# A change to a kernel

A Trainium2 kernel in raw Bass. Each change is traced through the code before it is run; then its result is given, and at the end why.

## The inputs

From the reference program:

~~~python
kernel_name = 'mk_dlrm_tower_d1_rec_r8_4e91fe'
~~~

The reference program's inputs, by name, type and shape:

~~~text
dense_ctx: float32 [512, 16]
ids: int32 [512, 39]
tbl_0: float32 [125000, 16]
tbl_1: float32 [1250, 16]
tbl_2: float32 [1000, 16]
tbl_3: float32 [1000, 16]
tbl_4: float32 [1250, 16]
tbl_5: float32 [12500, 16]
tbl_6: float32 [12500, 16]
tbl_7: float32 [1250, 16]
tbl_8: float32 [1000, 16]
tbl_9: float32 [1250, 16]
tbl_10: float32 [1000, 16]
tbl_11: float32 [1000, 16]
tbl_12: float32 [1000, 16]
tbl_13: float32 [12500, 16]
tbl_14: float32 [12500, 16]
tbl_15: float32 [1000, 16]
tbl_16: float32 [1000, 16]
tbl_17: float32 [1250, 16]
tbl_18: float32 [12500, 16]
tbl_19: float32 [125000, 16]
tbl_20: float32 [1250, 16]
tbl_21: float32 [1250, 16]
tbl_22: float32 [12500, 16]
tbl_23: float32 [12500, 16]
tbl_24: float32 [125000, 16]
tbl_25: float32 [1000, 16]
tbl_26: float32 [1000, 16]
tbl_27: float32 [1250, 16]
tbl_28: float32 [12500, 16]
tbl_29: float32 [125000, 16]
tbl_30: float32 [1250, 16]
tbl_31: float32 [1250, 16]
tbl_32: float32 [12500, 16]
tbl_33: float32 [125000, 16]
tbl_34: float32 [125000, 16]
tbl_35: float32 [12500, 16]
tbl_36: float32 [125000, 16]
tbl_37: float32 [125000, 16]
tbl_38: float32 [1000, 16]
W_top1: float32 [400, 512]
b_top1: float32 [512]
W_top2: float32 [512, 256]
b_top2: float32 [256]
W_top3: float32 [256, 1]
L0_rec_w0: float32 [1521, 128]
L0_rec_w1: float32 [4992, 128]
L0_rec_w2: float32 [4992, 128]
L0_rec_b0: float32 [128]
L0_rec_b1: float32 [128]
L0_rec_b2: float32 [128]
~~~

## The kernel

This version passes the check below. Parts that the changes do not touch are left out, as marked.

~~~python
from contextlib import ExitStack
import concourse.bass as bass
from concourse import mybir
ALU = mybir.AluOpType
ACT = mybir.ActivationFunctionType
F32 = mybir.dt.float32
I32 = mybir.dt.int32
AX_X = mybir.AxisListType.X
P = 128
BATCH = 512
FIELDS = 39
EMB = 16
UNITS = 128
LAYERS = 3
TILE_B = 32
TILES = BATCH // TILE_B
N = TILE_B * EMB
H = N // 2
GROUP = P // TILE_B
GROUPS = -(-FIELDS // GROUP)
LAST_GROUP = FIELDS - GROUP * (GROUPS - 1)
# ... lines 22 to 38 stand in the diff
    return out
CHUNKS = chunks()
NCH = len(CHUNKS)
XB_ROW = [sum(n for _, _, n in CHUNKS[:c]) for c in range(NCH + 1)]
FIRST_P = PLAIN_IN.index(0)
LAST_P = NCH - 1 - PLAIN_IN[::-1].index(0)
NP = PAIRS // 2
STEPS = 2 * NCH
RING = 14
RING_AT = [0, 3, 6, 10, 0, 3, 7, 11, 0, 4, 8, 11, 0, 3, 7, 11, 0, 4, 8, 0, 4, 10]
def ring_back(s):
    n = CHUNKS[s % NCH][2]
    for d in range(1, STEPS + 1):
        r = (s - d) % STEPS
        if RING_AT[r] < RING_AT[s] + n and RING_AT[s] < RING_AT[r] + CHUNKS[r % NCH][2]:
# ... lines 54 to 63 stand in the diff
def build(nc, ids_in, base_in, masks_in, table, xt, xq, dense_t, w0a, w0b, w1, w2, b0, b1, b2,
          wt1, bt1, wt2, bt2, wt3, out):
    ctx = ExitStack()
    with ctx:
        def sb(name, shape, dt=F32):
            return ctx.enter_context(nc.sbuf_tensor(name, shape, dt))
        def pb(name):
            return ctx.enter_context(nc.psum_tensor(name, [P, N], F32))
        def sem(name):
            return ctx.enter_context(nc.semaphore(name))
# ... lines 74 to 80 stand in the diff
        x3 = sb("x3", [WIDE, N])
        xr = sb("xr", [WIDE, STEPS0, N])
        xb = sb("xb", [P, FIELDS, N])
        z = sb("z", [P, RING, N])
        sums = sb("sums", [P, SUM_SLOTS, 3, 2, H])
        w0_sb = sb("w0_sb", [WIDE, STEPS0, UNITS])
        w_sb = [None, sb("w1_sb", [P, FIELDS, UNITS]), sb("w2_sb", [P, FIELDS, UNITS])]
        s_sb = [None, sb("s1_sb", [P, 3, PAIRS, UNITS // 2]), sb("s2_sb", [P, 3, PAIRS, UNITS // 2])]
        bias = sb("bias", [P, LAYERS])
        ones = sb("ones", [P, UNITS // 2])
        traw0 = sb("traw0", [P, N])
        raw12 = sb("raw12", [P, N])
        sq = sb("sq", [P, 2, N])
        v = sb("v", [P, N])
        cross = sb("cross", [P, N])
        ssum = sb("ssum", [P, LAYERS, TILE_B])
        inv = sb("inv", [P, LAYERS, TILE_B])
        rnorm = sb("rnorm", [P, LAYERS, TILE_B])
        feat = sb("feat", [P, TILES + LAYERS - 1, LAYERS, TILE_B])
        bt1_sb = sb("bt1_sb", [P, TOP1 // P])
        bt2_sb = sb("bt2_sb", [P, TOP2 // P])
        wt3_sb = sb("wt3_sb", [P, TOP2 // P])
# ... lines 103 to 109 stand in the diff
        acc0 = pb("acc0")
        acc = [None, pb("acc1"), pb("acc2")]
        mix_ps = pb("mix_ps")
        p7_ps = pb("p7_ps")
        t_ps = [pb("t0_ps"), pb("t1_ps")]
        nrm_ps = pb("nrm_ps")
        nrm, root, prod, half, dsum = (
# ... lines 117 to 125 stand in the diff
        w_loaded = [None, sem("w1_loaded"), sem("w2_loaded")]
        bias_loaded, small_loaded = sem("bias_loaded"), sem("small_loaded")
        w0_ready = sem("w0_ready")
        s_step = [None, sem("s1_step"), sem("s2_step")]
        ones_ready, pads_ready = sem("ones_ready"), sem("pads_ready")
        x3_loaded, x3_copied = sem("x3_loaded"), sem("x3_copied")
        xr_loaded = [sem(f"xr_loaded{g}") for g in range(len(LOADS0))]
        xb_loaded = [sem(f"xb_loaded{c}") for c in range(NCH)]
        z0_ready = sem("z0_ready")
        z_ready, z_used = sem("z_ready"), sem("z_used")
        sums_ready = sem("sums_ready")
        acc0_ready = sem("acc0_ready")
        cross_ready, p1_ready, u2_ready = sem("cross_ready"), sem("p1_ready"), sem("u2_ready")
        v_step, v_used = sem("v_step"), sem("v_used")
        scaled_ready = sem("scaled_ready")
        t1_ready, t0_ready = sem("t1_ready"), sem("t0_ready")
# ... lines 142 to 147 stand in the diff
        h1_acc, h1_ready = sem("h1_acc"), sem("h1_ready")
        h2_acc, h2_ready = sem("h2_acc"), sem("h2_ready")
        y_acc, y_ready, y_written = sem("y_acc"), sem("y_ready"), sem("y_written")
        def at_first(i):
            return isinstance(i, int) and i == 0
        def chunks_to(i, k, c):
            return STEPS * i + (k - 1) * NCH + c + 1
        def mix_no(i, k):
# ... lines 156 to 166 stand in the diff
                        pool.wait_ge(xt_written, 64 * i)
                        pool.wait_ge(mixed_ready, i)
                    nc.gpsimd.tensor_tensor(rows_of[:, :], ids_sb[:, bass.ts(i, GROUPS)], base_sb[:, :],
                                            ALU.add).then_inc(rows_ready, 1)
                    pool.wait_ge(rows_ready, i + 1)
                    pool.sem_inc(rows_seen, 1)
                for g in groups:
# ... lines 174 to 188 stand in the diff
                                        ALU.add).then_inc(mixed_ready, 1)
            def pair_sums(i, k, c):
                p = CHUNKS[c][1]
                at = RING_AT[(k - 1) * NCH + c]
                n = (k - 1) * NP + p
                b11, t3 = z[:, at:at + 2, N1], z[:, at:at + 2, N2]
                b2 = z[:, at + 2:at + 4, :].rearrange("p r (h n) -> p h r n", h=2)
                t2, t41 = sums[:, n % SUM_SLOTS, 0, :, :], sums[:, n % SUM_SLOTS, 1:3, :, :]
                pool.wait_ge(z_ready, chunks_to(i, k, c))
                before = [(kk, cc) for kk in (1, 2) for cc in range(NCH) if CHUNKS[cc][0] == "P"]
# ... lines 199 to 201 left out
                elif not at_first(i):
                    pool.wait_ge(z_used, chunks_to(i - 1, kk, cc))
                done = 2 * (2 * NP * i + n)
                nc.gpsimd.tensor_tensor(t2, t3, b11, ALU.add).then_inc(sums_ready, 1)
                pool.wait_ge(sums_ready, done + 1)
                t2_twice = t2.rearrange("p (a r) n -> p a r n", a=1).broadcast_to([P, 2, 2, H])
                nc.gpsimd.tensor_tensor(t41, b2, t2_twice, ALU.subtract).then_inc(sums_ready, 1)
            def tile(i, mix=True, gathers=True, last=False):
                for k in (1, 2):
                    for c in range(NCH):
# ... lines 212 to 218 left out
                        if k == 2 and c == LAST_P and gathers:
                            gather(i + 2, range(5, GROUPS))
                        if k == 2 and c == FIRST_P + 1 and last:
                            nc.gpsimd.memset(xb[:, 3:5, :], 0.0).then_inc(pads_ready, 1)
            gather(0, range(GROUPS))
            mix_rows(0)
            gather(1, range(GROUPS))
            tile(0)
            with pool.Fori(1, TILES - 2) as i:
                tile(i)
            tile(TILES - 2, gathers=False)
            tile(TILES - 1, mix=False, gathers=False, last=True)
        @block.sync
# ... lines 232 to 268 stand in the diff
                             bass.AP(src.tensor, src.offset, [[0, P], [1, rows * N]])).then_inc(xb_loaded[c], 16)
            def load_chunk(i, c):
                t, d, rows = CHUNKS[c]
                plain = xt[bass.ds(i, 1), :, :].rearrange("a m n -> (a m) n")
                mix = xq[bass.ds(i, 1), :, :].rearrange("a m n -> (a m) n")
                if t == "D":
                    load_rows(c, plain, d, rows, XB_ROW[c])
                else:
                    load_rows(c, mix, 2 * d, 2, XB_ROW[c])
                    load_rows(c, plain, pair_fields(d)[0][1], 2, XB_ROW[c] + 2)
# ... lines 279 to 285 stand in the diff
            sp.dma_start(w_sb[2][:, :, :], w2.rearrange("(m h) o -> h m o", h=P)).then_inc(w_loaded[2], 16)
            write_rows(1)
            write_mixed(1)
            sp.wait_ge(xt_written, 128)
            sp.wait_ge(acc0_ready, 1)
            load_layer0(1)
            def load_fields(i):
                sp.wait_ge(xq_written, 16 * (i + 1))
                for c in range(NCH):
                    sp.wait_ge(z_ready, chunks_to(i - 1, 2, c))
                    load_chunk(i, c)
            with sp.Fori(1, TILES - 1) as i:
# ... lines 298 to 300 left out
                sp.wait_ge(xt_written, 64 * (i + 2))
                sp.wait_ge(acc0_ready, i + 1)
                load_layer0(i + 1)
            load_fields(TILES - 1)
            sp.wait_ge(z_ready, chunks_to(TILES - 1, 2, 0))
            sp.dma_start(wt1_sb, wt1[0:LAYERS * P, :].rearrange("(k p) o -> p k o", p=P)
                         ).then_inc(small_loaded, 16)
# ... lines 308 to 315 stand in the diff
        @block.scalar
        def _(act):
            for k, b in enumerate((b0, b1, b2)):
                act.dma_start(bias[:, k:k + 1], b.rearrange("(p a) -> p a", a=1)).then_inc(bias_loaded, 16)
            act.wait_ge(ones_ready, 1)
# ... lines 321 to 329 stand in the diff
                          allow_slow_non_contiguous=True).then_inc(small_loaded, 16)
            act.dma_start(wt3_sb[:, :], wt3.rearrange("(k p) a -> p (k a)", p=P),
                          allow_slow_non_contiguous=True).then_inc(small_loaded, 16)
            def evacuate0(i):
                act.wait_ge(acc0_ready, i + 1)
                if not at_first(i):
                    act.wait_ge(t0_ready, i)
                    act.wait_ge(feat_ready, i)
                nc.scalar.activation(sq[:, 0, :], acc0[:, :], ACT.Square, bias=bias[:, 0:1]).then_inc(sq_ready[0], 1)
# ... lines 339 to 345 stand in the diff
                n = mix_no(i, k)
                act.wait_ge(z_used, chunks_to(i, k, LAST_P))
                if not (at_first(i) and k == 1):
                    act.wait_ge(v_step, 5 * n)
                    act.wait_ge(v_used, n)
                nc.scalar.copy(cross[RIGHT, N2], mix_ps[LEFT, N2]).then_inc(cross_ready, 1)
                nc.scalar.copy(p7_ps[RIGHT, N2], mix_ps[LEFT, N1]).then_inc(cross_ready, 1)
                act.wait_ge(v_step, 5 * n + 2)
                nc.scalar.copy(cross[LEFT, N1], cross[RIGHT, N2]).then_inc(u2_ready, 1)
                nc.scalar.copy(v[LEFT, N1], mix_ps[RIGHT, N1]).then_inc(p1_ready, 1)
            def evacuate1(i, last=False):
                act.wait_ge(v_used, mix_no(i, 1) + 1)
                if not last:
                    act.wait_ge(z0_ready, len(LOADS0) * (i + 2))
                nc.scalar.copy(t_ps[1][:, :], raw12[:, :]).then_inc(t1_ready, 1)
                if not at_first(i):
                    act.wait_ge(ssum_ready[2], i)
                nc.scalar.activation(sq[:, 1, :], raw12[:, :], ACT.Square).then_inc(sq_ready[1], 1)
            def evacuate2(i):
                act.wait_ge(scaled_ready, i + 1)
                act.wait_ge(ssum_ready[1], i + 1)
                nc.scalar.activation(sq[:, 1, :], raw12[:, :], ACT.Square, bias=bias[:, 2:3]).then_inc(sq_ready[2], 1)
                nc.scalar.activation(raw12[:, :], raw12[:, :], ACT.Identity,
                                     bias=bias[:, 2:3]).then_inc(raw_ready[2], 1)
            def square_root(event, k0, k1):
                act.wait_ge(nrm_ready, event + 1)
                nc.scalar.activation(root[:, k0:k1, :], nrm[:, k0:k1, :], ACT.Sqrt).then_inc(root_ready, 1)
            def tile(i, first=False, last=False):
                if not first:
# ... lines 375 to 382 left out
                square_root(i + 1, *layers_of(first, last))
            evacuate0(0)
            square_root(0, 0, 1)
            tile(0, first=True)
            with act.Fori(1, TILES - 1) as i:
                tile(i)
            tile(TILES - 1, last=True)
# ... lines 390 to 396 stand in the diff
                                     bias=bt1_sb[:, j:j + 1]).then_inc(h1_ready, 1)
            for j in range(TOP2 // P):
                act.wait_ge(h2_acc, j + 1)
                nc.scalar.activation(h2[:, j, :], t_ps[j][:, :], ACT.Relu,
                                     bias=bt2_sb[:, j:j + 1]).then_inc(h2_ready, 1)
            act.wait_ge(y_acc, 1)
            nc.scalar.copy(y_sb, nrm_ps[0:1, :]).then_inc(y_ready, 1)
        @block.vector
        def _(dve):
            def over_d(x):
# ... lines 407 to 435 stand in the diff
                        xr[0:n, k0:k1, :], ALU.mult).then_inc(z0_ready, 1)
            def products(i, k, c):
                s = (k - 1) * NCH + c
                (kind, _, n), at = CHUNKS[c], RING_AT[s]
                if c == 0:
# ... lines 441 to 444 left out
                if back <= s:
                    dve.wait_ge(z_used, STEPS * i + s - back + 1)
                elif not at_first(i):
                    dve.wait_ge(z_used, STEPS * (i - 1) + s - back + 1 + STEPS)
                nc.vector.tensor_tensor(
                    z[:, at:at + n, :],
                    t_ps[k - 1][:, :].rearrange("p (a n) -> p a n", a=1).broadcast_to([P, n, N]),
                    xb[:, XB_ROW[c]:XB_ROW[c] + n, :], ALU.mult).then_inc(z_ready, 1)
            def shared_sums(i, k):
                n = mix_no(i, k)
                dve.wait_ge(cross_ready, 2 * n + 1)
                nc.vector.tensor_tensor(cross[RIGHT, N2], cross[RIGHT, N2], mix_ps[RIGHT, N1],
                                        ALU.add).then_inc(v_step, 1)
                dve.wait_ge(v_step, 5 * n + 1)
                nc.vector.tensor_tensor(cross[RIGHT, N2], cross[RIGHT, N2], mix_ps[RIGHT, N2],
                                        ALU.add).then_inc(v_step, 1)
                dve.wait_ge(v_step, 5 * n + 2)
                dve.wait_ge(cross_ready, 2 * n + 2)
                nc.vector.tensor_tensor(v[RIGHT, N1], cross[RIGHT, N2], p7_ps[RIGHT, N1], ALU.add).then_inc(v_step, 1)
                dve.wait_ge(v_step, 5 * n + 3)
                nc.vector.tensor_tensor(v[RIGHT, N2], v[RIGHT, N1], p7_ps[RIGHT, N2], ALU.add).then_inc(v_step, 1)
                dve.wait_ge(u2_ready, n + 1)
                nc.vector.tensor_tensor(v[LEFT, N2], cross[LEFT, N1], mix_ps[LEFT, N1], ALU.add).then_inc(v_step, 1)
            def add_shared(i, k):
                n = mix_no(i, k)
                dve.wait_ge(z_used, chunks_to(i, k, NCH - 1))
                dve.wait_ge(v_step, 5 * n + 5)
                dve.wait_ge(p1_ready, n + 1)
                if k == 1:
                    nc.vector.scalar_tensor_tensor(raw12[:, :], acc[1][:, :], bias[:, 1:2], v[:, :],
                                                   ALU.add, ALU.add).then_inc(v_used, 1)
                else:
                    nc.vector.tensor_tensor(acc[2][:, :], acc[2][:, :], v[:, :], ALU.add).then_inc(v_used, 1)
                    dve.wait_ge(v_used, n + 1)
                    nc.vector.tensor_tensor(by_sample(raw12[:, :]), by_sample(acc[2][:, :]),
                                            over_d(rnorm[:, 1, :]), ALU.mult).then_inc(scaled_ready, 1)
# ... lines 481 to 492 stand in the diff
                nc.vector.tensor_tensor(prod[:, k0:k1, :], nrm[:, k0:k1, :], inv[:, k0:k1, :],
                                        ALU.mult).then_inc(norm_step, 1)
                dve.wait_ge(norm_step, 4 * event + 2)
                nc.vector.scalar_tensor_tensor(half[:, k0:k1, :], prod[:, k0:k1, :], -0.5, inv[:, k0:k1, :],
                                               ALU.mult, ALU.mult).then_inc(norm_step, 1)
                dve.wait_ge(norm_step, 4 * event + 3)
                nc.vector.scalar_tensor_tensor(rnorm[:, k0:k1, :], half[:, k0:k1, :], 1.5, inv[:, k0:k1, :],
                                               ALU.add, ALU.mult).then_inc(norm_step, 1)
                dve.wait_ge(norm_step, 4 * event + 4)
                cols = feat[:, bass.ds(event, 1), :, :].rearrange("p a k b -> p (a k) b")
                nc.vector.tensor_tensor(cols[:, k0:k1, :], dsum[:, k0:k1, :], rnorm[:, k0:k1, :],
                                        ALU.mult).then_inc(feat_ready, 1)
            def scale0(i):
                nc.vector.scalar_tensor_tensor(by_sample(t_ps[0][:, :]), by_sample(acc0[:, :]), bias[:, 0:1],
                                               over_d(rnorm[:, 0, :]), ALU.add, ALU.mult).then_inc(t0_ready, 1)
            def tile(i, first=False, last=False):
                for c in range(NCH):
                    products(i, 1, c)
                    if c == 2 and not first:
                        shared_sums(i - 1, 2)
                    if c == 5 and not first:
# ... lines 514 to 525 stand in the diff
                    products(i, 2, c)
                    if c == 4:
                        norm_sums(1, i)
                    if c == 6 and not last:
                        norm_sums(0, i + 1)
                    if c == 10:
                        normalize(i + 1, *layers_of(first, last))
                        if not last:
# ... lines 534 to 544 stand in the diff
            scale0(0)
            tile(0, first=True)
            with dve.Fori(1, TILES - 1) as i:
                tile(i)
            tile(TILES - 1, last=True)
            shared_sums(TILES - 1, 2)
            add_shared(TILES - 1, 2)
            norm_sums(2, TILES - 1)
            normalize(TILES + 1, 2, 3)
        @block.tensor
        def _(pe):
            def layer0(i):
                if not at_first(i):
                    pe.wait_ge(raw_ready[0], i)
                    pe.wait_ge(t0_ready, i)
                for g, (k0, k1) in enumerate(LOADS0):
                    pe.wait_ge(z0_ready, len(LOADS0) * i + g + 1)
                    for k in range(k0, k1):
                        n = WIDE if k < STEPS0 - 1 else NARROW
                        for o in (LEFT, RIGHT):
                            last = nc.tensor.matmul(acc0[o, :], w0_sb[0:n, k, o], xr[0:n, k, :],
                                                    start=(k == 0), stop=(k == STEPS0 - 1))
                last.then_inc(acc0_ready, 1)
            def direct(i, k, c):
                _, field, n = CHUNKS[c]
                at = RING_AT[(k - 1) * NCH + c]
                for r in range(n):
                    for o in (LEFT, RIGHT):
                        last = nc.tensor.matmul(acc[k][o, :], w_sb[k][:, field + r, o], z[:, at + r, :],
                                                start=(c == 0 and r == 0), stop=(c == NCH - 1 and r == n - 1),
                                                skip_group_check=True)
                last.then_inc(z_used, 1)
            def pairs(i, k, c):
                p = CHUNKS[c][1]
                at = RING_AT[(k - 1) * NCH + c]
                n = (k - 1) * NP + p
                slot = n % SUM_SLOTS
                first, final = c == FIRST_P, c == LAST_P
# ... lines 583 to 585 left out
                for r, (a, b) in enumerate(pair_fields(p)):
                    s4 = s_sb[k][:, 2, 2 * p + r, :]
                    block(acc[k], LEFT, N1, w_sb[k][:, b, LEFT], z[:, at + 2 + r, N1])
                    block(mix_ps, RIGHT, N1, w_sb[k][:, a, LEFT], z[:, at + r, N1], first and r == 0, final and r == 1)
                    block(acc[k], LEFT, N2, s4, z[:, at + 2 + r, N2])
                    block(p7_ps, RIGHT, N1, w_sb[k][:, a, RIGHT], z[:, at + r, N2], first and r == 0, final and r == 1)
                done = 2 * (2 * NP * i + n)
                pe.wait_ge(sums_ready, done + 1)
                block(mix_ps, LEFT, N2, s_sb[k][:, 1, 2 * p, :], sums[:, slot, 0, 0, :], first, final)
                block(mix_ps, RIGHT, N2, s_sb[k][:, 1, 2 * p + 1, :], sums[:, slot, 0, 1, :], False, final)
                pe.wait_ge(sums_ready, done + 2)
                for r, (a, b) in enumerate(pair_fields(p)):
                    block(mix_ps, LEFT, N1, s_sb[k][:, 0, 2 * p + r, :], sums[:, slot, 2, r, :], False, final and r == 1)
                    last = block(acc[k], RIGHT, N1, w_sb[k][:, b, RIGHT], sums[:, slot, 1, r, :])
                last.then_inc(z_used, 1)
            def layer(i, k, chunks, first=False):
                for c in chunks:
                    if c == 0 and not at_first(i):
                        if k == 1:
                            pe.wait_ge(v_used, mix_no(i - 1, 1) + 1)
# ... lines 606 to 612 stand in the diff
                    pe.wait_ge(z_ready, chunks_to(i, k, c))
                    if CHUNKS[c][0] == "D":
                        direct(i, k, c)
                    else:
                        pairs(i, k, c)
            def add_partitions(event, k0, k1):
                for k in range(k0, k1):
                    pe.wait_ge(ssum_ready[k], event - k + 1)
                if not at_first(event):
                    pe.wait_ge(feat_ready, event)
                for o in (LEFT, RIGHT):
                    last = nc.tensor.matmul(nrm_ps[o, k0 * TILE_B:k1 * TILE_B], ones[:, :],
                                            ssum[:, k0:k1, :].rearrange("p k b -> p (k b)"),
                                            start=True, stop=True)
                last.then_inc(nrm_ready, 1)
            def tile(i, first=False, last=False):
                layer(i, 1, range(NCH), first)
                if not last:
                    layer0(i + 1)
# ... lines 632 to 638 stand in the diff
            tile(0, first=True)
# ... lines 640 to 646 stand in the diff
            for j in range(TOP1 // P):
                o = slice(j * P, (j + 1) * P)
                if j == 2:
                    pe.wait_ge(v_step, 5 * mix_no(TILES, 1))
                    pe.wait_ge(p1_ready, mix_no(TILES, 1))
                    add_partitions(TILES + 1, 2, 3)
# ... lines 653 to 659 stand in the diff
                nc.tensor.matmul(h1_ps[j][:, :], wt1_sb[:, LAYERS - 1, o], feat[:, LAYERS - 1:LAYERS - 1 + TILES, LAYERS - 1, :],
                                 start=False, stop=True).then_inc(h1_acc, 1)
            for k in range(TOP1 // P):
                pe.wait_ge(h1_ready, k + 1)
                for j in range(TOP2 // P):
                    last = nc.tensor.matmul(t_ps[j][:, :], wt2_sb[:, k, j * P:(j + 1) * P], h1[:, k, :],
                                            start=(k == 0), stop=(k == TOP1 // P - 1))
                    if k == TOP1 // P - 1:
# ... lines 668 to 673 left out
def kernel(**inputs):
    import numpy as np
# ... lines 676 to 678 left out
    a = {name: np.ascontiguousarray(v) for name, v in inputs.items()}
    tables = [a[f"tbl_{f}"] for f in range(FIELDS)]
    vocab = [t.shape[0] for t in tables]
    starts = np.concatenate([[0], np.cumsum(vocab)])[:FIELDS]
    ids = np.zeros((BATCH, GROUPS * GROUP), np.int32)
    ids[:, :FIELDS] = a["ids"]
    ids = ids.reshape(TILES, TILE_B, GROUPS, GROUP).transpose(3, 1, 0, 2).reshape(P, TILES * GROUPS)
    base = np.zeros(GROUPS * GROUP, np.int32)
    base[:FIELDS] = starts
    base = np.repeat(base.reshape(GROUPS, GROUP).T, TILE_B, axis=0)
    w0 = a["L0_rec_w0"].reshape(FIELDS, FIELDS, UNITS)
    w0a, w0b = (np.zeros((WIDE, STEPS0, UNITS), np.float32) for _ in range(2))
    h = np.arange(FIELDS)
# ... lines 692 to 701 stand in the diff
        "w1": a["L0_rec_w1"], "w2": a["L0_rec_w2"], "b0": a["L0_rec_b0"], "b1": a["L0_rec_b1"],
        "b2": a["L0_rec_b2"], "wt1": a["W_top1"], "bt1": a["b_top1"], "wt2": a["W_top2"], "bt2": a["b_top2"],
        "wt3": a["W_top3"],
    }
    nc = bacc.Bacc("TRN2", target_bir_lowering=False, num_devices=1, dynamic_dma_scratch_size=4096)
    t = {n: nc.dram_tensor(f"in_{n}", v.shape, mb.dt.from_np(v.dtype), kind="ExternalInput").ap()
         for n, v in ins.items()}
    xt = nc.dram_tensor("xt", [TILES, XT_ROWS, N], mb.dt.float32, kind="Internal").ap()
    xq = nc.dram_tensor("xq", [TILES, PAIRS, N], mb.dt.float32, kind="Internal").ap()
    out = nc.dram_tensor("out_y", [BATCH, 1], mb.dt.float32, kind="ExternalOutput").ap()
    build(nc, t["ids"], t["base"], t["masks"], t["table"], xt, xq, t["dense_t"], t["w0a"], t["w0b"], t["w1"], t["w2"],
          t["b0"], t["b1"], t["b2"], t["wt1"], t["bt1"], t["wt2"], t["bt2"], t["wt3"], out)
    r = run(nc, [{f"in_{n}": v for n, v in ins.items()}], core_ids=[0])
    return r.results[0]["out_y"]
~~~

## The check

Each version is built for the chip and then run in the instruction-level simulator with its race detector on. The run must end, and the outputs must be finite and agree with the reference within bounds. A version can fail by a data race, a semaphore race, a deadlock, NaN or inf, wrong values, a read of memory that it has not written, or a refusal by the build. The simulator fills memory that was never written with NaN and refuses most reads of bytes that still belong to an earlier tile.

## Change 1, to the kernel above

~~~diff
--- before.py
+++ after.py
@@ -22,17 +22,16 @@
 SHIFTS = FIELDS // 2 + 1
 PER_STEP = 3
 STEPS0 = -(-SHIFTS // PER_STEP)
-SHIFT_OF = [[PER_STEP * k + j + 1 for j in range(PER_STEP)] for k in range(STEPS0 - 1)] + [[SHIFTS - 1, 0]]
+SHIFT_OF = [[k + STEPS0 * j for j in range(PER_STEP) if k + STEPS0 * j < SHIFTS] for k in range(STEPS0)]
 WIDE = PER_STEP * FIELDS
-NARROW = 2 * FIELDS
+NARROW = len(SHIFT_OF[-1]) * FIELDS
 XT_ROWS = FIELDS + SHIFTS - 1
 LOADS0 = [(0, 2), (2, 4), (4, 6), (6, 7)]
 PAIR_GROUPS = 3
-PAIRED = 2 * GROUP * PAIR_GROUPS
-PAIRS = PAIRED // 2
+PAIRS = GROUP * PAIR_GROUPS
 PLAIN_IN = [3, 3, 0, 0, 3, 0, 0, 3, 0, 0, 3]
 def chunks():
-    out, field, p = [], PAIRED, 0
+    out, field, p = [], 2 * PAIRS, 0
     for n in PLAIN_IN:
         out.append(("D", field, n) if n else ("P", p, 4))
         field, p = field + n, p + (not n)
@@ -54,10 +53,12 @@
             return d
 RING_BACK = [ring_back(s) for s in range(STEPS)]
 SUM_SLOTS = 2
+QUADS = [q for q in ((0, PAIRS // GROUP, GROUP), (PAIRS // GROUP, 1, PAIRS % GROUP)) if q[2]]
 LEFT, RIGHT = slice(0, UNITS // 2), slice(UNITS // 2, UNITS)
 N1, N2 = slice(0, H), slice(H, N)
 TOP1, TOP2 = 512, 256
 DENSE = 16
+DENSE_AT = 32
 def pair_fields(p):
     q, j = p // 2, 2 * (p % 2)
     return [(2 * GROUP * q + j + r, 2 * GROUP * q + GROUP + j + r) for r in range(2)]
@@ -74,7 +75,7 @@
         ids_sb = sb("ids_sb", [P, TILES * GROUPS], I32)
         base_sb = sb("base_sb", [P, GROUPS], I32)
         rows_of = sb("rows_of", [P, GROUPS], I32)
-        masks = sb("masks", [P, 2, PAIR_GROUPS, EMB])
+        masks = sb("masks", [P, 2])
         gathered = sb("gathered", [P, GROUPS, EMB])
         masked = sb("masked", [P, PAIR_GROUPS, EMB])
         mixed = sb("mixed", [P, PAIR_GROUPS, EMB])
@@ -103,7 +104,7 @@
         warm = sb("warm", [P, 1])
         w0m = z[0:WIDE, 0:2, :].rearrange("p a n -> p (a n)")[:, 0:STEPS0 * UNITS].rearrange(
             "p (k o) -> p k o", k=STEPS0)
-        wt1_sb, wt1d_sb, dense_sb = xb[:, 0:3, :], xb[:, 3, :], xb[:, 4, :]
+        wt1_sb, wt1d_sb, dense_sb = xb[:, 0:3, :], xb[:, 3, 0:P], xb[:, 4, :]
         wt2_sb = xb[:, 5:7, :].rearrange("p a n -> p (a n)").rearrange("p (k o) -> p k o", o=TOP2)
         h1, h2 = z[:, 0:4, :], z[:, 4:6, :]
         y_sb = traw0[0:1, :]
@@ -117,9 +118,9 @@
             nrm_ps[:, r * LAYERS * TILE_B:(r + 1) * LAYERS * TILE_B].rearrange("p (k b) -> p k b", k=LAYERS)
             for r in range(5))
         h1_ps = [acc0, acc[1], mix_ps, p7_ps]
-        ids_loaded = sem("ids_loaded")
+        ids_loaded, masks_loaded = sem("ids_loaded"), sem("masks_loaded")
         rows_ready, rows_seen = sem("rows_ready"), sem("rows_seen")
-        rows_gathered = sem("rows_gathered")
+        rows_gathered, last_gathered = sem("rows_gathered"), sem("last_gathered")
         mixed_step, mixed_ready = sem("mixed_step"), sem("mixed_ready")
         xt_written, xq_written = sem("xt_written"), sem("xq_written")
         w0a_loaded, w0b_loaded = sem("w0a_loaded"), sem("w0b_loaded")
@@ -142,6 +143,7 @@
         sq_ready = [sem(f"sq_ready{k}") for k in range(LAYERS)]
         raw_ready = [sem("raw_ready0"), None, sem("raw_ready2")]
         ssum_ready = [sem(f"ssum_ready{k}") for k in range(LAYERS)]
+        dsum_ready = [sem(f"dsum_ready{k}") for k in range(LAYERS)]
         nrm_ready, root_ready = sem("nrm_ready"), sem("root_ready")
         norm_step = sem("norm_step")
         feat_ready = sem("feat_ready")
@@ -156,11 +158,22 @@
             return 2 * i + k - 1
         def layers_of(first=False, last=False):
             return (1 if last else 0), (2 if first else 3)
+        def load_x(engine, i):
+            blk = xt[bass.ds(i, 1), :, :].rearrange("a m n -> (a m) n")
+            src = bass.AP(blk.tensor, blk.offset, [[0, PER_STEP], [N, FIELDS], [1, N]])
+            engine.dma_start(x3[:, :], src).then_inc(x3_loaded, 16)
+        def load_shifted(engine, i, g):
+            k0, k1 = LOADS0[g]
+            shifts = len(SHIFT_OF[k1 - 1])
+            blk = xt[bass.ds(i, 1), :, :].rearrange("a m n -> (a m) n")
+            src = bass.AP(blk.tensor, blk.offset + k0 * N, [[STEPS0 * N, shifts], [N, FIELDS], [1, (k1 - k0) * N]])
+            engine.dma_start(xr[0:shifts * FIELDS, k0:k1, :].rearrange("p k n -> p (k n)"),
+                             src).then_inc(xr_loaded[g], 16)
         block = ctx.enter_context(nc.Block())
         @block.gpsimd
         def _(pool):
             nc.gpsimd.memset(ones[:, :], 1.0).then_inc(ones_ready, 1)
-            pool.wait_ge(ids_loaded, 48)
+            pool.wait_ge(ids_loaded, 32)
             def gather(i, groups):
                 if groups[0] == 0:
                     if not at_first(i):
@@ -174,15 +187,20 @@
                     n = P if g < GROUPS - 1 else LAST_GROUP * TILE_B
                     nc.gpsimd.indirect_dma_start(
                         gathered[0:n, g, :], None, table[:, :],
-                        bass.IndirectOffsetOnAxis(rows_of[0:n, g:g + 1], 0)).then_inc(rows_gathered, 16)
+                        bass.IndirectOffsetOnAxis(rows_of[0:n, g:g + 1], 0)
+                        ).then_inc(rows_gathered if g < GROUPS - 1 else last_gathered, 16)
+            def over_row(x):
+                return x.rearrange("p (a b) -> p a b", a=1).broadcast_to([P, PAIR_GROUPS, EMB])
             def mix_rows(i):
                 both = gathered[:, 0:2 * PAIR_GROUPS, :].rearrange("p (q s) d -> p q s d", s=2)
-                pool.wait_ge(rows_gathered, 16 * GROUPS * (i + 1))
-                if not at_first(i):
+                pool.wait_ge(rows_gathered, 16 * (GROUPS - 1) * (i + 1))
+                if at_first(i):
+                    pool.wait_ge(masks_loaded, 16)
+                else:
                     pool.wait_ge(xq_written, 16 * i)
-                nc.gpsimd.tensor_tensor(masked[:, :, :], both[:, :, 1, :], masks[:, 1, :, :],
+                nc.gpsimd.tensor_tensor(masked[:, :, :], both[:, :, 1, :], over_row(masks[:, 1:2]),
                                         ALU.mult).then_inc(mixed_step, 1)
-                nc.gpsimd.tensor_tensor(mixed[:, :, :], both[:, :, 0, :], masks[:, 0, :, :],
+                nc.gpsimd.tensor_tensor(mixed[:, :, :], both[:, :, 0, :], over_row(masks[:, 0:1]),
                                         ALU.mult).then_inc(mixed_step, 1)
                 pool.wait_ge(mixed_step, 2 * i + 2)
                 nc.gpsimd.tensor_tensor(mixed[:, :, :], mixed[:, :, :], masked[:, :, :],
@@ -232,37 +250,31 @@
         def _(sp):
             sp.dma_start(ids_sb[:, :], ids_in).then_inc(ids_loaded, 16)
             sp.dma_start(base_sb[:, :], base_in).then_inc(ids_loaded, 16)
-            sp.dma_start(masks[:, :, :, :], masks_in).then_inc(ids_loaded, 16)
+            sp.dma_start(masks[:, :], masks_in).then_inc(masks_loaded, 16)
             sp.dma_start(w0m, w0b).then_inc(w0b_loaded, 16)
             sp.dma_start(w0_sb[:, :, :], w0a).then_inc(w0a_loaded, 16)
             sp.dma_start(w_sb[1][:, :, :], w1.rearrange("(m h) o -> h m o", h=P)).then_inc(w_loaded[1], 16)
             def write_rows(i):
-                sp.wait_ge(rows_gathered, 16 * GROUPS * (i + 1))
-                for first, rows in ((0, FIELDS), (FIELDS, SHIFTS - 1)):
-                    full, rest = divmod(rows, GROUP)
-                    blk = xt[bass.ds(i, 1), first:first + rows, :].rearrange("a m n -> (a m) n")
-                    sp.dma_start(blk[0:full * GROUP, :].rearrange("(g f) (b d) -> (f b) g d", f=GROUP, d=EMB),
-                                 gathered[:, 0:full, :]).then_inc(xt_written, 16)
-                    sp.dma_start(blk[full * GROUP:rows, :].rearrange("f (b d) -> (f b) d", d=EMB),
-                                 gathered[0:rest * TILE_B, full, :]).then_inc(xt_written, 16)
+                def write(first, g0, g1, fields=GROUP):
+                    blk = xt[bass.ds(i, 1), first:first + (g1 - g0 - 1) * GROUP + fields, :].rearrange(
+                        "a (g f) (b d) -> (a f b) g d", f=fields, d=EMB)
+                    sp.dma_start(blk, gathered[0:fields * TILE_B, g0:g1, :]).then_inc(xt_written, 16)
+                full, rest = divmod(SHIFTS - 1, GROUP)
+                sp.wait_ge(rows_gathered, 16 * (GROUPS - 1) * (i + 1))
+                write(0, 0, GROUPS - 1)
+                write(FIELDS, 0, full)
+                write(FIELDS + full * GROUP, full, full + 1, rest)
+                sp.wait_ge(last_gathered, 16 * (i + 1))
+                write((GROUPS - 1) * GROUP, GROUPS - 1, GROUPS, LAST_GROUP)
             def write_mixed(i):
                 sp.wait_ge(mixed_ready, i + 1)
                 blk = xq[bass.ds(i, 1), :, :].rearrange("a m n -> (a m) n")
                 sp.dma_start(blk.rearrange("(q f) (b d) -> (f b) q d", f=GROUP, d=EMB),
                              mixed[:, :, :]).then_inc(xq_written, 16)
-            def load_layer0(i, with_x3=True):
-                blk = xt[bass.ds(i, 1), :, :].rearrange("a m n -> (a m) n")
-                if with_x3:
-                    for j in range(PER_STEP):
-                        sp.dma_start(x3[j * FIELDS:(j + 1) * FIELDS, :], blk[0:FIELDS, :]).then_inc(x3_loaded, 16)
-                for g, (k0, k1) in enumerate(LOADS0[:-1]):
-                    for j in range(PER_STEP):
-                        src = bass.AP(blk.tensor, blk.offset + (PER_STEP * k0 + j + 1) * N,
-                                      [[N, FIELDS], [PER_STEP * N, k1 - k0], [1, N]])
-                        sp.dma_start(xr[j * FIELDS:(j + 1) * FIELDS, k0:k1, :], src).then_inc(xr_loaded[g], 16)
-                for j, s in enumerate(SHIFT_OF[-1]):
-                    sp.dma_start(xr[j * FIELDS:(j + 1) * FIELDS, STEPS0 - 1, :],
-                                 blk[s:s + FIELDS, :]).then_inc(xr_loaded[-1], 16)
+            def load_layer0(i):
+                load_x(sp, i)
+                for g in range(len(LOADS0)):
+                    load_shifted(sp, i, g)
             def load_rows(c, blk, first, rows, at):
                 src = blk[first:first + rows, :].rearrange("m n -> (m n)")
                 sp.dma_start(xb[:, at:at + rows, :].rearrange("p m n -> p (m n)"),
@@ -279,7 +291,8 @@
             write_rows(0)
             write_mixed(0)
             sp.wait_ge(xt_written, 64)
-            load_layer0(0, with_x3=False)
+            load_shifted(sp, 0, 0)
+            load_shifted(sp, 0, 2)
             sp.wait_ge(xq_written, 16)
             for c in range(NCH):
                 load_chunk(0, c)
@@ -308,8 +321,11 @@
             sp.wait_ge(z_ready, chunks_to(TILES - 1, 2, 2))
             sp.dma_start(wt2_sb, wt2.rearrange("(k p) o -> p k o", p=P)).then_inc(small_loaded, 16)
             sp.wait_ge(pads_ready, 1)
-            sp.dma_start(wt1d_sb[0:DENSE, :], wt1[LAYERS * P:LAYERS * P + DENSE, :]).then_inc(small_loaded, 16)
-            sp.dma_start(dense_sb[0:DENSE, :], dense_t).then_inc(small_loaded, 16)
+            for j in range(TOP1 // P):
+                r = slice(j * DENSE_AT, j * DENSE_AT + DENSE)
+                sp.dma_start(wt1d_sb[r, :], wt1[LAYERS * P:LAYERS * P + DENSE, j * P:(j + 1) * P]
+                             ).then_inc(small_loaded, 16)
+                sp.dma_start(dense_sb[r, :], dense_t).then_inc(small_loaded, 16)
             sp.wait_ge(y_ready, 1)
             sp.dma_start(out.rearrange("b a -> a b"), y_sb).then_inc(y_written, 16)
             sp.wait_ge(y_written, 16)
@@ -321,9 +337,9 @@
             nc.scalar.activation(warm[:, :], ones[:, 0:1], ACT.Sqrt)
             act.wait_ge(bias_loaded, 48)
             act.wait_ge(xt_written, 64)
-            for j in range(PER_STEP):
-                act.dma_start(x3[j * FIELDS:(j + 1) * FIELDS, :],
-                              xt[0, 0:FIELDS, :]).then_inc(x3_loaded, 16)
+            load_x(act, 0)
+            load_shifted(act, 0, 1)
+            load_shifted(act, 0, 3)
             act.dma_start(bt1_sb[:, :], bt1.rearrange("(k p) -> p k", p=P),
                           allow_slow_non_contiguous=True).then_inc(small_loaded, 16)
             act.dma_start(bt2_sb[:, :], bt2.rearrange("(k p) -> p k", p=P),
@@ -339,7 +355,7 @@
                 nc.scalar.activation(traw0[:, :], acc0[:, :], ACT.Identity,
                                      bias=bias[:, 0:1]).then_inc(raw_ready[0], 1)
             def copy_x(i):
-                act.wait_ge(x3_loaded, 16 * PER_STEP * (i + 1))
+                act.wait_ge(x3_loaded, 16 * (i + 1))
                 act.wait_ge(z_ready, STEPS * (i - 1))
                 nc.scalar.copy(t_ps[1][0:WIDE, :], x3[:, :]).then_inc(x3_copied, 1)
             def carry(i, k):
@@ -390,7 +406,7 @@
             carry(TILES - 1, 2)
             evacuate2(TILES - 1)
             square_root(TILES + 1, 2, 3)
-            act.wait_ge(small_loaded, 7 * 16)
+            act.wait_ge(small_loaded, 13 * 16)
             for j in range(TOP1 // P):
                 act.wait_ge(h1_acc, j + 1)
                 nc.scalar.activation(h1[:, j, :], h1_ps[j][:, :], ACT.Relu,
@@ -407,29 +423,32 @@
                 return x.rearrange("p (b a) -> p b a", a=1).broadcast_to([P, TILE_B, EMB])
             def by_sample(x):
                 return x.rearrange("p (b d) -> p b d", d=EMB)
-            def mixed_weights(k):
-                pairs = w_sb[k][:, 0:PAIRED, :].rearrange("p (q s j) o -> p q s j o", s=2, j=GROUP)
-                a11, a21 = pairs[:, :, 0, :, LEFT], pairs[:, :, 0, :, RIGHT]
-                a12, a22 = pairs[:, :, 1, :, LEFT], pairs[:, :, 1, :, RIGHT]
-                s1, s2, s4 = (s_sb[k][:, r, :, :].rearrange("p (q j) o -> p q j o", j=GROUP) for r in range(3))
-                dve.wait_ge(w_loaded[k], 16)
-                nc.vector.tensor_tensor(s1, a21, a22, ALU.add).then_inc(s_step[k], 1)
-                dve.wait_ge(s_step[k], 1)
-                nc.vector.tensor_tensor(s2, s1, a11, ALU.subtract).then_inc(s_step[k], 1)
-                dve.wait_ge(s_step[k], 2)
-                nc.vector.tensor_tensor(s4, a12, s2, ALU.subtract).then_inc(s_step[k], 1)
-                nc.vector.tensor_tensor(a21, a11, a21, ALU.subtract).then_inc(s_step[k], 1)
+            def mixed_weights(k, part):
+                for q, groups, count in QUADS:
+                    rows = w_sb[k][:, 2 * GROUP * q:2 * GROUP * (q + groups), :].rearrange(
+                        "p (q s j) o -> p q s j o", s=2, j=GROUP)
+                    a11, a21 = rows[:, :, 0, 0:count, LEFT], rows[:, :, 0, 0:count, RIGHT]
+                    a12, a22 = rows[:, :, 1, 0:count, LEFT], rows[:, :, 1, 0:count, RIGHT]
+                    mine = slice(GROUP * q, GROUP * q + groups * count)
+                    s1, s2, s4 = (s_sb[k][:, r, mine, :].rearrange("p (q j) o -> p q j o", j=count) for r in range(3))
+                    if part:
+                        dve.wait_ge(s_step[k], part * len(QUADS))
+                    else:
+                        dve.wait_ge(w_loaded[k], 16)
+                    out_, x, y, op = [(s1, a21, a22, ALU.add), (s2, s1, a11, ALU.subtract),
+                                      (s4, a12, s2, ALU.subtract), (a21, a11, a21, ALU.subtract)][part]
+                    nc.vector.tensor_tensor(out_, x, y, op).then_inc(s_step[k], 1)
             def products0(i, groups):
                 if at_first(i):
-                    dve.wait_ge(x3_loaded, 16 * PER_STEP)
+                    dve.wait_ge(x3_loaded, 16)
                     x = x3[:, :]
                 else:
                     dve.wait_ge(x3_copied, i)
                     x = t_ps[1][0:WIDE, :]
                 for g in groups:
                     k0, k1 = LOADS0[g]
-                    loads, n = (PER_STEP, WIDE) if k1 < STEPS0 else (2, NARROW)
-                    dve.wait_ge(xr_loaded[g], 16 * loads * (i + 1))
+                    n = WIDE if k1 < STEPS0 else NARROW
+                    dve.wait_ge(xr_loaded[g], 16 * (i + 1))
                     nc.vector.tensor_tensor(
                         xr[0:n, k0:k1, :],
                         x[0:n, :].rearrange("p (a n) -> p a n", a=1).broadcast_to([n, k1 - k0, N]),
@@ -481,12 +500,15 @@
             def norm_sums(k, i):
                 raw = traw0 if k == 0 else raw12
                 dve.wait_ge(sq_ready[k], i + 1)
+                nc.vector.tensor_reduce(ssum[:, k, :], by_sample(sq[:, min(k, 1), :]),
+                                        axis=AX_X, op=ALU.add).then_inc(ssum_ready[k], 1)
                 if k != 1:
                     dve.wait_ge(raw_ready[k], i + 1)
-                nc.vector.tensor_reduce(dsum[:, k, :], by_sample(raw[:, :]), axis=AX_X, op=ALU.add)
-                nc.vector.tensor_reduce(ssum[:, k, :], by_sample(sq[:, min(k, 1), :]),
-                                        axis=AX_X, op=ALU.add).then_inc(ssum_ready[k], 1)
+                nc.vector.tensor_reduce(dsum[:, k, :], by_sample(raw[:, :]), axis=AX_X,
+                                        op=ALU.add).then_inc(dsum_ready[k], 1)
             def normalize(event, k0, k1):
+                for k in range(k0, k1):
+                    dve.wait_ge(dsum_ready[k], event - k + 1)
                 dve.wait_ge(root_ready, event + 1)
                 nc.vector.reciprocal(inv[:, k0:k1, :], root[:, k0:k1, :]).then_inc(norm_step, 1)
                 dve.wait_ge(norm_step, 4 * event + 1)
@@ -514,12 +536,12 @@
                         add_shared(i - 1, 2)
                     if c == 6 and not first:
                         norm_sums(2, i - 1)
-                    if c == 6 and first:
-                        mixed_weights(2)
+                    if c >= NCH - 4 and first:
+                        mixed_weights(2, c - NCH + 4)
                     if c == 8 and not last:
                         products0(i + 1, (0,))
                     if c == 10 and not last:
-                        products0(i + 1, (1, 2, 3))
+                        products0(i + 1, (1, 2, 3,))
                 shared_sums(i, 1)
                 add_shared(i, 1)
                 for c in range(NCH):
@@ -534,11 +556,9 @@
                             scale0(i + 1)
             dve.wait_ge(w0a_loaded, 16)
             dve.wait_ge(w0b_loaded, 16)
-            nc.vector.tensor_tensor(w0_sb[:, 0:STEPS0 - 1, :], w0_sb[:, 0:STEPS0 - 1, :],
-                                    w0m[:, 0:STEPS0 - 1, :], ALU.add).then_inc(w0_ready, 1)
-            nc.vector.tensor_tensor(w0_sb[0:FIELDS, STEPS0 - 1, :], w0_sb[0:FIELDS, STEPS0 - 1, :],
-                                    w0m[0:FIELDS, STEPS0 - 1, :], ALU.add).then_inc(w0_ready, 1)
-            mixed_weights(1)
+            nc.vector.tensor_tensor(w0_sb[:, :, :], w0_sb[:, :, :], w0m, ALU.add).then_inc(w0_ready, 1)
+            for part in range(4):
+                mixed_weights(1, part)
             products0(0, range(len(LOADS0)))
             norm_sums(0, 0)
             normalize(0, 0, 1)
@@ -606,7 +626,7 @@
                         else:
                             pe.wait_ge(scaled_ready, i)
                     if first and c == 0:
-                        pe.wait_ge(s_step[k], 4)
+                        pe.wait_ge(s_step[k], 4 * len(QUADS))
                     if c == FIRST_P and not (at_first(i) and k == 1):
                         pe.wait_ge(v_step, 5 * mix_no(i, k))
                         pe.wait_ge(p1_ready, mix_no(i, k))
@@ -632,7 +652,7 @@
                 layer(i, 2, range(0, 7), first)
                 add_partitions(i + 1, *layers_of(first, last))
                 layer(i, 2, range(7, NCH), first)
-            pe.wait_ge(w0_ready, 2)
+            pe.wait_ge(w0_ready, 1)
             pe.wait_ge(ones_ready, 1)
             layer0(0)
             add_partitions(0, 0, 1)
@@ -640,7 +660,7 @@
             with pe.Fori(1, TILES - 1) as i:
                 tile(i)
             tile(TILES - 1, last=True)
-            pe.wait_ge(small_loaded, 7 * 16)
+            pe.wait_ge(small_loaded, 13 * 16)
             pe.wait_ge(feat_ready, TILES + 1)
             pe.wait_ge(raw_ready[0], TILES)
             pe.wait_ge(v_used, mix_no(TILES - 1, 1) + 1)
@@ -653,7 +673,9 @@
                 for k in range(LAYERS - 1):
                     nc.tensor.matmul(h1_ps[j][:, :], wt1_sb[:, k, o], feat[:, k:k + TILES, k, :],
                                      start=(k == 0), stop=False)
-                nc.tensor.matmul(h1_ps[j][:, :], wt1d_sb[:, o], dense_sb[:, :], start=False, stop=False)
+            for j in range(TOP1 // P):
+                r = slice(j * DENSE_AT, (j + 1) * DENSE_AT)
+                nc.tensor.matmul(h1_ps[j][:, :], wt1d_sb[r, :], dense_sb[r, :], start=False, stop=False)
             pe.wait_ge(feat_ready, TILES + 2)
             for j in range(TOP1 // P):
                 o = slice(j * P, (j + 1) * P)
@@ -692,10 +714,10 @@
     for k, shifts in enumerate(SHIFT_OF):
         for j, s in enumerate(shifts):
             w0a[j * FIELDS:(j + 1) * FIELDS, k] = w0[h, (h + s) % FIELDS]
-            w0b[j * FIELDS:(j + 1) * FIELDS, k] = w0[(h + s) % FIELDS, h]
+            if s:
+                w0b[j * FIELDS:(j + 1) * FIELDS, k] = w0[(h + s) % FIELDS, h]
     second = (np.arange(P) % TILE_B >= TILE_B // 2).astype(np.float32)
-    masks = np.stack([1.0 - 2.0 * second, second], axis=1)[:, :, None, None]
-    masks = np.broadcast_to(masks, (P, 2, PAIR_GROUPS, EMB)).astype(np.float32)
+    masks = np.stack([1.0 - 2.0 * second, second], axis=1).astype(np.float32)
     ins = {
         "ids": np.ascontiguousarray(ids), "base": np.ascontiguousarray(base), "masks": np.ascontiguousarray(masks), "table": np.concatenate(tables),
         "dense_t": np.ascontiguousarray(a["dense_ctx"].T), "w0a": w0a, "w0b": w0b,
~~~

### Trace

**Step 1. Hunks in order.**
- Constants: `SHIFT_OF` regrouped, `NARROW` derived, `PAIRS` renamed arithmetic; `QUADS`, `DENSE_AT` added.
- `masks` becomes [P, 2]; `wt1d_sb` becomes `xb[:, 3, 0:P]`.
- New semaphores `masks_loaded`, `last_gathered`, `dsum_ready[k]`.
- `load_x`, `load_shifted`: one DMA each for `x3` and an `xr` range.
- Pool: `ids_loaded` 32, the last gather on its own semaphore, masks broadcast.
- SP: `write_rows` rewritten, `load_layer0` shortened, first loads split between SP and ACT, dense blocks loaded four times.
- ACT: `x3_loaded` 16*(i+1), `small_loaded` 13*16.
- DVE: `mixed_weights` in parts, `products0` counts, `norm_sums` reordered, `normalize` waits, a single `w0` add.
- PE: `s_step`, `w0_ready` and `small_loaded` counts, dense matmuls by row block.
- Host: `w0b` guarded by `if s`, masks smaller.

**Step 2. Does the shift layout cover each product once?** SHIFTS = 20, STEPS0 = 7. k=0 gives [0,7,14], k=5 gives [5,12,19], k=6 gives [6,13]. All of 0..19 appear once, NARROW = 78, and shift 0 contributes only through `w0a`. `load_shifted` puts row k+7j+h on partition 39j+h. Highest row: k=5, j=2, h=38 gives 57, inside XT_ROWS = 58. For g=3, `shifts` = 2 and 78 partitions are loaded, exactly what `n = NARROW` reads. The values hold.

**Step 3. Are the new DMA operands acceptable?** The source is [3, 39, 512] against a destination [117, 512]; element totals agree at 59904, and the SBUF partition is dim 0 only. The Trainium skill describes the engine count as computed from each side's slowest dim, which permits different splits. Whether the builder demands equal shapes is not printed; a small doubt remains.

**Step 4. Do `xr` and `x3` counts match?** Each `xr_loaded[g]` gets one 16 per tile; for i=0, g=0,2 come from SP and g=1,3 from ACT. `products0` waits 16*(i+1). `x3_loaded` gets 16 from ACT at tile 0, then 16 from SP per tile. The SP loads for tile 1 follow `acc0_ready` 1, which follows the products that waited for the tile 0 loads. One outstanding DMA per semaphore, so each wait has one meaning.

**Step 5. Gather and row writes.** GROUPS = 10, so `rows_gathered` rises 144 per tile and `last_gathered` 16. `write(0,0,9)` covers rows 0..35, `write(39,0,4)` rows 39..54, `write(55,4,5,3)` rows 55..57, and the final one rows 36..38 after `last_gathered`. Four writes keep `xt_written` at 64. The next gather waits for `xt_written` 64*i and `mixed_ready` i, so neither `gathered` nor `rows_of` is overwritten early, though `mixed_ready` no longer implies the tenth gather. `mix_rows` reads groups 0..5 only.

**Step 6. Masks.** `masks[:, 1:2]` becomes [P,1,1] broadcast to [P,3,16], the shape of `both[:, :, 1, :]`. `masks_loaded` 16 is awaited at tile 0 before the first read, and `ids_loaded` has two DMAs for 32. Nothing goes stale there.

**Step 7. Weights.** PAIRS = 12, so `QUADS` = [(0,3,4)], the second entry having count 0. Part p waits `s_step` p and the final value is 4, which PE awaits. For k=2 parts 0..3 run at c = 7..10, before layer 2. The whole `w0` add reads `w0m` of 896 columns, all loaded, and signals 1. Products overwrite `z` only after the chain `w0_ready`, `acc0_ready`, `root_ready`.

**Step 8. Dense tail.** `small_loaded`: wt1, wt2, eight block DMAs and three from ACT give 13. Each row block is 32 partitions starting at 0, 32, 64 or 96; its upper 16 rows were zeroed by the memset behind `pads_ready`. Each block writes a different bank `h1_ps[j]`, so two row tiles do not share a bank.

**Step 9. What did the old order in `norm_sums` protect?** Old: reduce into `dsum`, then reduce into `ssum` with `.then_inc(ssum_ready[k], 1)`. In-order DVE completion meant that `ssum_ready` covered the `dsum` write too. New: the `ssum` reduce signals first, then `dve.wait_ge(raw_ready[k], i + 1)`, then the reduce into `dsum` with `dsum_ready`.
Raw buffers first: `traw0` is rewritten by `evacuate0(i)` after `feat_ready` i, which follows `normalize`, which waits for `dsum_ready`. `raw12` is rewritten by DVE itself, after `add_shared`'s wait for `z_used`, or by ACT after `scaled_ready`, a later DVE instruction. Both are ordered.

**Step 10. Where does `dsum` live?** `nrm, root, prod, half, dsum` are slices of `nrm_ps` for r in range(5), 96 columns each: dsum is columns 384..479 of one 512-column bank, all 128 partitions. `add_partitions` writes `nrm_ps[o, ...]` for LEFT and RIGHT, thus all four quadrants of that bank. What orders it against the `dsum` write? PE waits for `ssum_ready[k]` and `feat_ready` only; `dsum_ready` is awaited only by DVE in `normalize`.

**Step 11. First trip by hand.** `norm_sums(0, 0)`: ACT Square raises `sq_ready[0]`; DVE reduces 512 columns into `ssum`, while ACT runs Identity and raises `raw_ready[0]`. `ssum_ready[0]` = 1. PE, finished with `layer0(0)`, is parked in `add_partitions(0, 0, 1)` and issues two matmuls into `nrm_ps`. DVE at the same moment starts the `dsum` reduce into the same bank. ACT then reads and writes `nrm_ps` in `square_root(0)` after `nrm_ready`, also with no wait for `dsum`. The Trainium skill's PSUM page says that any two engines on one bank and quadrant collide even at different columns, and that hardware does not arbitrate.
Middle tile: the last statistic is `norm_sums(0, i+1)` at c == 6; its `ssum_ready[0]` admits event i+1 with `dsum[:, 0]` still pending. Last tile: layers 1 and 2, final signal from `norm_sums(1, 15)`, same gap. Event 16 repeats it with k = 2.

**Step 12. Would another edge close it?** `feat_ready` event refers to the preceding event. `raw_ready` is an ACT signal before the `dsum` reduce. No printed PE or ACT wait follows that reduce. Elsewhere the kernel splits simultaneous accesses of `mix_ps` by LEFT and RIGHT, in different quadrants; here both sides cover all quadrants.

**Step 13. Weighing.** Values, counts and loads are sound on paper; the DMA shape question is a minor refusal risk. The unordered PE and ACT accesses to the `nrm_ps` bank against the DVE `dsum` write appear at event 0, on practically every schedule. The forecast is a PSUM bank conflict reported as a data race.

Verdict before the run: it fails with a data race (chance of passing: 8 in 100).

### Result

The version failed with a data race.

~~~text
PsumBankConflict: PSUM bank conflict (core 0): PE WRITE(nrm_ps) and the earlier DVE WRITE(nrm_ps) both use PSUM bank 7, partitions 0-31, and nothing orders them: the earlier instruction is DVE instruction #11 and engine PE is only synchronized with DVE instructions through #10.
Prior Instruction I-1075 : DVE TensorReduce wait:S[raw_ready0]>=1 out=[dt.float32@nrm_ps_set+384:[[512, 128], [1, 32]]] in=[dt.float32@traw0_set:[[512, 128], [16, 32], [1, 16]]] op=AluOpType.add axis=AxisListType.X  update:S[dsum_ready0]++1
Current Instruction I-1598 :  PE Matmult wait:S[ssum_ready0]>=1 out=[dt.float32@nrm_ps_set:[[512, 64], [1, 32]]] in=[dt.float32@ssum_set:[[96, 128], [1, 32]], dt.float32@ones_set:[[64, 128], [1, 64]]] start_tensor_calc=True stop_tensor_calc=True tile_size=(128, 64) tile_position=(0, 0) 
~~~

## Trying a fix

Steps 9 to 11 already found this fault. The message's DVE instruction #11 is the reduce at `nrm_ps_set+384`, signalling `dsum_ready0`. The PE Matmult waits only for `ssum_ready0`, so PE knows DVE through #10. Both use bank 7. `add_partitions` needs each layer's `dsum_ready`, which also orders ACT through `nrm_ready`.

~~~diff
--- before.py
+++ after.py
@@ -639,4 +639,5 @@
                 for k in range(k0, k1):
                     pe.wait_ge(ssum_ready[k], event - k + 1)
+                    pe.wait_ge(dsum_ready[k], event - k + 1)
                 if not at_first(event):
                     pe.wait_ge(feat_ready, event)
~~~

Every event's matmuls now follow all `dsum` reduces of their layers, and `square_root` follows through `nrm_ready`. The count `event - k + 1` is the one `normalize` uses. The next `dsum` signals come after `root_ready`, so the count stays ordered. The `raw_ready` signals precede `square_root` on ACT, so no cycle appears. `ssum_ready` still serves ACT. The untested dense row blocks at the tail remain the main risk. Chance of passing: 85 in 100.

The patched version passed the check.

The run confirms that the wait on `dsum_ready[k]` in `add_partitions` closes the conflict, and that the dense row blocks pass; the patched version was not run on a chip. It cures the fault. What it gives up is the overlap of the matmuls into `nrm_ps` with the last `dsum` reduce. That "The `raw_ready` signals precede `square_root` on ACT" rests, for `tile`, partly on left-out lines.

## Why change 1 failed

The rule comes from the message and the Trainium skill's PSUM page: two engines on one bank and quadrant collide even at disjoint columns. Before the change, `ssum_ready[k]` sat on the second reduce, so by the in-order VectorE queue it covered the `dsum` write as well.

The page reports error 1004 and mostly dropped VectorE writes, so a run on a chip can end with that error and wrong values when the two overlap.

The trace in hindsight. The forecast was right; steps 9 to 11 decided it. Two details are false. First, step 11 ends with "Event 16 repeats it with k = 2", but event 16 is the last tile's own event, `add_partitions(i + 1, ...)` with i = 15, and the final one with k = 2 is event 17, `add_partitions(TILES + 1, 2, 3)`. At event 17 the gap is real. Second, step 11's "same gap" for the last tile is false: `norm_sums(1, 15)` runs at c == 4, before `products(i, 2, 5)`, and PE waits for the `z_ready` of chunks 5 and 6 in `layer(i, 2, range(0, 7), first)` before `add_partitions(16, 1, 3)`. By the in-order VectorE queue those waits cover the `dsum` reduces of layers 1 and 2. So step 12's "No printed PE or ACT wait follows that reduce" is too broad: it holds for k = 0, and for k = 2 at event 17. The forecast is not affected, because event 0 has the gap. Recounted: five slices of 96 columns put `dsum` at 384 to 479; thirteen increments reach `small_loaded`; 9 gathers give 144; `QUADS` holds one entry, so `s_step` ends at 4. Step 5's 36..38 and 55..57 agree with `write`. The result settles step 3's doubt about refusal: the version was built and ran to the conflict, and the patched version keeps `load_x` and `load_shifted`. The ACT conflict named in step 11 is not in the message; in the patched version `square_root` waits for `nrm_ready`, which PE raises only after its waits on `dsum_ready[k]`.

To carry over. When two instructions on one engine swap places, list everything that the later one's semaphore used to cover, including writes at other columns of a PSUM bank that the waiting engine touches.
